# A change to a kernel

A Trainium2 kernel in raw Bass. Each change is traced through the code before it is run; then its result is given, and at the end why.

## The inputs

From the reference program:

~~~python
kernel_name = 'mk_gnn_preln_d4_gnn_r8_78c9fd'
~~~

The reference program's inputs, by name, type and shape:

~~~text
x: float32 [6250, 64]
src: int32 [206250]
dst: int32 [206250]
edge_type_16: int32 [206250]
edge_type_32: int32 [206250]
edge_weight: float32 [206250]
L1_gnn_beta: float32 [2]
L2_gnn_weight: float32 [16, 64, 64]
L3_gnn_basis: float32 [30, 64, 64]
L3_gnn_coeff: float32 [32, 30]
L3_gnn_self_weight: float32 [64, 64]
L3_gnn_bias: float32 [64]
~~~

## The kernel

This version passes the check below. Parts that the changes do not touch are left out, as marked.

~~~python
import concourse.bass as bass
from concourse import mybir
from contextlib import ExitStack
F32 = mybir.dt.float32
BF16 = mybir.dt.bfloat16
I32 = mybir.dt.int32
ALU = mybir.AluOpType
ACT = mybir.ActivationFunctionType
AX = mybir.AxisListType.X
P = 128
ITEMS = 6
RING = 6
# ... lines 13 to 15 left out
D = 64
ROW = D + 1
FIELDS = 6
# ... lines 19 to 24 stand in the diff
    def __init__(self, nodes, edges, rel_a, rel_b, bases):
        self.nodes, self.edges = nodes, edges
        self.rel_a, self.rel_b, self.bases = rel_a, rel_b, bases
        self.blocks = -(-nodes // P)
        self.last = nodes - (self.blocks - 1) * P
        self.lanes, self.cols = P, -(-edges // P)
        self.full, self.rest = edges // self.cols, edges % self.cols
        self.stage = max(c for c in range(1, 27) if self.cols % (2 * c) == 0)
        self.stages = self.cols // (2 * self.stage)
        ends = [min(3, self.stages), min(8, self.stages)]
        while ends[-1] < self.stages:
# ... lines 36 to 42 stand in the diff
        self.items = self.groups * ITEMS
        self.banks = -(-self.blocks // PER_BANK)
        assert self.blocks == self.banks * PER_BANK and self.banks < 8
        assert all((b * 37) >> 8 == b // PER_BANK for b in range(self.blocks))
        assert self.last < P, "a row behind the last node serves the padding"
class At:
    def __init__(self, rnd, slot, ring=RING):
        self.turn, self.part = rnd, slot // RING
        self.rnd = rnd * (ring // RING) + self.part if ring > RING else rnd
        self.slot = slot % RING
        self.two, self.three = slot % 2, slot % 3
        self.g = rnd * ring + slot
def gnn_program(nc, x, src, dst, type_a, type_b, weight, beta, w_a, basis, coeff, w_self, bias, out):
    pl = Plan(x.shape[0], src.shape[0], w_a.shape[0], coeff.shape[0], basis.shape[0])
    NB, LANES, COLS, NI, NG = pl.blocks, pl.lanes, pl.cols, pl.items, pl.groups
# ... lines 58 to 67 left out
    FULL_TURNS = NI // P
    locals_ = scratch("locals_", ((FULL_TURNS + 1) * P * P,), BF16)
    ctx = ExitStack()
    with ctx:
        def sb(name, shape, dt=F32):
            return ctx.enter_context(nc.sbuf_tensor(name, shape, dt))
        def sem(name):
            return ctx.enter_context(nc.semaphore(name))
        WCOLS = (pl.rel_a + pl.rel_b + 1) * D
        ZW = max(8 * COLS, 2 * NB * D + NB * ROW + (RING + 2) * ITEMS * ROW,
                 2 * NB * D + WCOLS)
# ... lines 79 to 85 stand in the diff
        src_c, dst_c, typ_c = zcol(0, I32), zcol(1, I32), zcol(2, I32)
        wgt_c, pos_c, tmp_c, run_c = zcol(3), zcol(5), zcol(6), zcol(7)
        bin_c, hot_c = zcol(4, BF16)[:, 0:COLS], zcol(4, BF16)[:, COLS:2 * COLS]
        tmp_i, run_i = zcol(6, I32), zcol(7, I32)
        out_w, in_w, key_f, out_exp = zcol(5), zcol(7), zcol(4), zcol(3)
# ... lines 91 to 99 stand in the diff
        pdi = pd[:, 0:NI * FIELDS].rearrange("p (n f) -> p n f", f=FIELDS)
        pdf = pd[:, 0:NI * FIELDS].bitcast(F32).rearrange("p (n f) -> p n f", f=FIELDS)
        basis_sb = pd[0:pl.bases, 0:D * D].bitcast(F32)
        relw_sb = pd[0:pl.rel_b, D * D:2 * D * D].bitcast(F32)
        o = 0
        x_sb = Z[:, o:o + NB * D].rearrange("p (b f) -> p b f", f=D)
        o += NB * D
        h_sb = Z[:, o:o + NB * D].rearrange("p (b f) -> p b f", f=D)
# ... lines 108 to 115 left out
        msg = Z[:, o:o + 2 * ITEMS * ROW].rearrange("p (s j f) -> p s j f", s=2, j=ITEMS)
# ... lines 117 to 121 left out
        pen_t = Z[:, NB * D:NB * D + RING * ITEMS * P // 2].bitcast(BF16).rearrange("p (s c) -> p s c", s=RING)
# ... lines 123 to 130 left out
        msg_d = pay_d[:, o:o + 3 * ITEMS * ROW].bitcast(F32).rearrange("p (s j f) -> p s j f", s=3, j=ITEMS)
# ... lines 132 to 135 left out
        WIDE = 512
        CHUNKS = -(-NI // WIDE)
        iota = sb("iota", [P, WIDE])
# ... lines 139 to 142 left out
        before = sb("before", [P, P])
        ones = sb("ones", [P, P])
        ones_b = sb("ones_b", [P, P], BF16)
        zeros = sb("zeros", [P, P])
# ... lines 147 to 164 left out
        block_of, place_of = Z[0:1, COLS:COLS + NI].bitcast(I32), Z[32:33, COLS:COLS + NI].bitcast(I32)
        packs = sb("packs", [33, NI // 2], I32)
        blocks, places = (packs[0:1, 0:NI // 3], ITEMS // 3), (packs[32:33, 0:NI // 2], ITEMS // 2)
        fresh = sb("fresh", [P, NI])
        idx = sb("idx", [P, RING, ITEMS], I32)
        hot_t = sb("hot_t", [P, RING, ITEMS, P], BF16)
        local_t = hot_t.rearrange("p s j e -> p (s j e)")[:, 0:(FULL_TURNS + 1) * P].rearrange("p (c l) -> p c l", l=P)
        less_ident_b = sb("less_ident_b", [P, P], BF16)
        less_lane = sb("less_lane", [P, 1])
# ... lines 174 to 181 stand in the diff
        keep = sb("keep", [P, RING, ITEMS])
        reached = hot_t[0:NB, :, :, :].rearrange("p s j n -> p (s j n)")
        shifted = sb("shifted", [P, 2, ITEMS])
        run_max = sb("run_max", [P, NB])
        out_sum = sb("out_sum", [P, NB])
        col_a = sb("col_a", [P, NB])
        col_b = sb("col_b", [P, NB])
        col_c = sb("col_c", [P, NB])
        h_parts = sb("h_parts", [P, 2, 4 * D], BF16)
        h_rest = sb("h_rest", [P, 2, D])
# ... lines 192 to 201 stand in the diff
        def by_bank(a):
            return a.rearrange("p (a b) f -> p a b f", b=PER_BANK)
        p_cnt, p_col, p_turn = prow[:, 0, :], prow[:, 1, :], prow[:, :, 0:P].bitcast(BF16)
# ... lines 205 to 208 left out
        pads_made, pads_stored = sem("pads_made"), sem("pads_stored")
# ... lines 210 to 214 left out
        scattered = [sem("scattered0"), sem("scattered1")]
        scatters_started = sem("scatters_started")
        bins_loaded_d = sem("bins_loaded_d")
# ... lines 218 to 224 stand in the diff
        dve_step = sem("dve_step")
        dve_asks_act, act_answers = sem("dve_asks_act"), sem("act_answers")
        table_made, table_stored = sem("table_made"), sem("table_stored")
# ... lines 228 to 231 left out
        blk_turned, ht_kept = sem("blk_turned"), sem("ht_kept")
# ... lines 233 to 236 left out
        idx_ready = sem("idx_ready")
        gathers_started = sem("gathers_started")
        gathered = [sem(f"gathered{s}") for s in range(RING)]
        local_turned, local_kept, local_stored = sem("local_turned"), sem("local_kept"), sem("local_stored")
# ... lines 241 to 246 stand in the diff
        msg_made, summed, added, part_added = sem("msg_made"), sem("summed"), sem("added"), sem("part_added")
        def done(n):
            return n + 1 + CREDIT
        EDGE, AGNN, PLAIN = "edge", "agnn", "plain"
        class Pass:
            def __init__(self, kind, every, gather, own, column=0, table=None):
                self.kind, self.column, self.table = kind, column, table
                self.every = every * NG
# ... lines 255 to 264 left out
        def block_at(at, j):
            three = at.known[j // 3]
            one = (three & 255, (three >> 8) & 255, three >> 16)[j % 3]
            return one.with_bounds(min_val=0, max_val=NB - 1)
        def place_at(at, j):
            two = at.known[j // 2]
            one = (two & 4095, two >> 12)[j % 2]
            return one.with_bounds(min_val=0, max_val=(pl.banks - 1) * 512 + (PER_BANK - 1) * ROW)
        def run_pass(eng, steps, table=None, wanted=0, count=NG, ring=RING):
            low, high = min(o for o, _ in steps), max(o for o, _ in steps)
            first = -low
            rounds = (count - high - first) // ring
            def read(start, n):
                per = table[1]
                return nc.values_load_multi_w_load_instructions(
                    table[0][:, bass.ds(start * per, n * per)], engines=[eng.engine], min_val=0, max_val=2 ** 24 - 1,
                    skip_runtime_bounds_check_because="numbers of blocks or places in PSUM, packed")[1]
            def edge(turns):
                base = max(turns.start + wanted, 0)
                n = min(turns.stop - 1 + wanted, count - 1) - base + 1
                known = read(base, n) if table is not None and n > 0 else ()
                for i in turns:
                    for off, step in steps:
                        g = i + off
                        if 0 <= g < count:
                            at = At(g // ring, g % ring, ring)
                            if table is not None and off == wanted:
                                at.known = known[(g - base) * table[1]:(g - base + 1) * table[1]]
                            step(at)
            edge(range(-high, first))
            with eng.Fori(0, rounds) as t:
                for k in range(ring):
                    if table is not None and k % PART == 0:
                        known = read(t * ring + (first + k + wanted), PART)
                    for off, step in steps:
                        g = first + k + off
                        at = At(t + g // ring, g % ring, ring)
                        if table is not None and off == wanted:
                            at.known = known[k % PART * table[1]:(k % PART + 1) * table[1]]
                        step(at)
            rest = range(first + ring * rounds, count - low)
            for i in range(0, len(rest), PART):
                edge(rest[i:i + PART])
# ... lines 308 to 317 left out
        def copy_piece(eng, copy, k, at, c):
# ... lines 319 to 321 left out
            copy(stg[:, slot, :], pbig[:, bank(k, at, c), :]).then_inc(chunk_kept[c], 1)
        LOCAL_TURNS = -(-(FULL_TURNS + (NI % P > 0)) // 4)
# ... lines 324 to 329 left out
        def _(sp):
            for s in chunk_stored:
                sp.sem_inc(s, 1)
            for s in chunk_kept:
                sp.sem_inc(s, 2)
            whole = pl.full * COLS
            sp.wait_ge(tails_made, 1)
            for to, given, loaded in ((wgt_c, weight, loaded_w), (dst_c, dst, loaded_dst), (src_c, src, loaded_src),
                                      (typ_c, type_a, loaded_types), (typ_b, type_b, loaded_types)):
                laned = given[0:whole].rearrange("(p c) -> p c", c=COLS)
                for start, end in LANE_CUTS:
                    sp.dma_start(to[start:end, :], laned[start:end, :]).then_inc(loaded, 16)
                if pl.rest:
                    sp.dma_start(to[pl.full:P, 0:pl.rest], given[whole:].unsqueeze(0)).then_inc(loaded, 16)
            if pl.rest:
                sp.dma_start(wgt_c[pl.full:P, pl.rest:COLS], weight[0:COLS - pl.rest].unsqueeze(0)).then_inc(loaded_w, 16)
            sp.dma_start(basis_sb, basis.rearrange("b i o -> b (i o)")).then_inc(loaded_basis, 16)
            sp.dma_start(coeff_t[:, :], coeff.rearrange("r b -> b r"), allow_slow_non_contiguous=True).then_inc(loaded_basis, 16)
            sp.dma_start(bias_sb[:, :], bias.unsqueeze(0).to_broadcast([P, D])).then_inc(loaded_small, 16)
            sp.dma_start(beta_sb[:, :], beta.unsqueeze(0).to_broadcast([P, 2])).then_inc(loaded_small, 16)
            sp.wait_ge(relw_kept, 8)
            sp.dma_start(rel_w.rearrange("r i o -> r (i o)"), relw_sb).then_inc(relw_stored, 16)
            sp.wait_ge(pads_made, 1)
            sp.dma_start(bins_dst.rearrange("(p n) f -> p (n f)", p=P), pd[:, 0:NI * FIELDS]).then_inc(pads_stored, 16)
            def stage(n, s):
                sp.dma_start(slot_d[0:LANES, s, :, :], payd[:, bass.ds((n * 2 + s) * CH, CH), :]).then_inc(staged[s], 16)
            for part, end in enumerate(pl.ends):
                sp.wait_ge(pay_ready, part + 1)
# ... lines 358 to 361 left out
                with sp.Fori(0, end - first) as t:
                    for s in range(2):
                        sp.wait_ge(scattered[s], (t + first) * (16 * CH))
# ... lines 365 to 370 stand in the diff
            if NI % P:
                sp.dma_start(locals_[FULL_TURNS * P * P:NI * P].rearrange("(n l) -> n l", l=P),
                             local_t[0:NI % P, FULL_TURNS, :]).then_inc(local_stored, 16)
            sp.wait_ge(local_stored, LOCAL_STORES)
            def chunk(own, c, s, size):
                sp.wait_ge(pen_made, done(own + (c - 1) * RING - 1))
                sp.dma_start(local_row[:, s, 0:size], locals_[bass.ds(c * CHUNK, size)].unsqueeze(0).to_broadcast([P, size])).then_inc(local_loaded[s], 16)
            for k in (1, 2):
                own = p_agnn[k - 1].own
                sp.wait_ge(pen_made, done(own - 1))
                for s in range(2):
                    sp.dma_start(local_row[:, s, :], locals_[s * CHUNK:(s + 1) * CHUNK].unsqueeze(0).to_broadcast([P, CHUNK])).then_inc(local_loaded[s], 16)
                sp.wait_ge(table_made, k + 1)
                sp.dma_start(tables[k].rearrange("(b p) f -> p b f", p=P), tab).then_inc(table_stored, 16)
# ... lines 385 to 389 left out
            for k, table in enumerate((table_a, table_b)):
                view = table.rearrange("(b p r) f -> b p (r f)", p=P, b=NB)
                def store(at):
                    for c in range(PER[k]):
                        slot = at.slot * PER[k] + c
                        sp.wait_ge(chunk_kept[c], CB[k][c] + at.g + 3)
                        sp.dma_start(view[at.g, :, c * 512:(c + 1) * 512], stg[:, slot, :]).then_inc(chunk_stored[slot], 16)
                run_pass(sp, [(0, store)], count=NB, ring=2)
            sp.wait_ge(out_made, 1)
            sp.dma_start(out[0:FULL * P, :].rearrange("(b p) f -> p b f", p=P), x_sb[:, 0:FULL, :]).then_inc(out_stored, 16)
            if FULL < NB:
                sp.dma_start(out[FULL * P:, :], x_sb[0:pl.last, FULL, :]).then_inc(out_stored, 16)
            sp.wait_ge(out_stored, 16 * (1 + (FULL < NB)))
        @block.gpsimd
        def _(pool):
            pool.sem_inc(gathers_started, CREDIT)
# ... lines 406 to 416 left out
            pool.wait_ge(pads_stored, 16)
            with pool.Fori(0, pl.stages) as t:
                for s in range(2):
                    pool.wait_ge(staged[s], (t + 1) * 16)
                    pool.sem_inc(scatters_started, 1)
                    for c in range(CH):
                        nc.gpsimd.indirect_dma_start(
                            bins_dst, bass.IndirectOffsetOnAxis(ap=slot_d[0:LANES, s, c, FIELDS:FIELDS + 1], axis=0),
                            slot_d[0:LANES, s, c, 0:FIELDS], None).then_inc(scattered[s], 16)
            def gather(ps_):
                used = msg_made if ps_.scaled else summed
                width = ROW if ps_.softmax else D
                def fetch(at):
                    n = ps_.gather + at.g
                    u = at.g + (ps_.gather if ps_.scaled else ps_.every)
                    pool.wait_ge(idx_ready, done(n))
                    pool.wait_ge(used, done(u - RING))
                    pool.sem_inc(gathers_started, 1)
                    for j in range(ITEMS):
                        nc.gpsimd.indirect_dma_start(
                            rows[:, at.slot, j, 0:width], None, ps_.table,
                            bass.IndirectOffsetOnAxis(ap=idx[:, at.slot, j:j + 1], axis=0)).then_inc(gathered[at.slot], 16)
                run_pass(pool, [(0, fetch)])
            for k, ps_ in enumerate([p_edge] + p_agnn):
                pool.wait_ge(table_stored, 16 * (k + 1))
                gather(ps_)
            for k, ps_ in enumerate(p_plain):
                for slot in range(2 * PER[k]):
                    pool.wait_ge(chunk_stored[slot], 16 * (stores_before(k, slot) + blocks_of(slot // PER[k])) + 1)
# ... lines 446 to 452 stand in the diff
            nc.scalar.activation(paydf[:, :, 3], tmp_c, ACT.Exp, scale=0.5)
            nc.scalar.activation(out_exp, out_w, ACT.Exp).then_inc(exps_made, 1)
            for k in range(8):
                act.wait_ge(relw_made, k + 1)
                nc.scalar.copy(relw_sb[:, k * 512:(k + 1) * 512], pbig[0:pl.rel_b, k % 4, :]).then_inc(relw_kept, 1)
# ... lines 458 to 462 left out
            def work(ps_):
                e, own = ps_.every, ps_.own
                def rows_wanted(at):
                    act.wait_ge(gathered[at.slot], ps_.gathers(at) * (16 * ITEMS))
                    nc.scalar.copy(idx[:, at.slot, :], pdi[:, bass.ds(at.g * ITEMS, ITEMS), ps_.column]).then_inc(idx_ready, 1)
                def penalty(at):
                    act.wait_ge(local_loaded[at.part], 16 * (own // NG * LOADS[at.part] + at.turn + 1))
                    act.wait_ge(spread, done(own + at.g - RING))
                    nc.scalar.activation(pen_t[:, at.slot, :], local_row[:, at.part, at.slot * ITEMS * P:(at.slot + 1) * ITEMS * P],
                                         ACT.Abs, bias=less_lane[:, 0:1], scale=BIG).then_inc(pen_made, 1)
                def narrow_hots(at):
                    act.wait_ge(pen_made, done(own + at.g))
                    act.wait_ge(edge_max, done(own + at.g - RING))
                    nc.scalar.activation(hot_t[:, at.slot, :, :].rearrange("p j e -> p (j e)"), pen_t[:, at.slot, :], ACT.Relu,
                                         bias=ones[:, 0:1], scale=-1.0 / BIG).then_inc(hot_t_made, 1)
                def wide_hots(at):
                    act.wait_ge(dst_rows, done(own + at.g - 2))
                    nc.scalar.activation(hot_32[:, at.two, :, :].rearrange("p j e -> p (j e)"), pen_t[:, at.slot, :], ACT.Relu,
                                         bias=ones[:, 0:1], scale=-1.0 / BIG).then_inc(hot_32_made, 1)
# ... lines 482 to 488 stand in the diff
                def factors(at):
                    act.wait_ge(fallen, done(own + at.g))
                    act.wait_ge(added, done(own + at.g - RING))
                    nc.scalar.activation(keep[:, at.slot, :], fall[:, at.two, :], ACT.Exp, scale=-1.0).then_inc(keep_made, 1)
                def scores_rounded(at):
                    act.wait_ge(spread, done(own + at.g - 2))
                    act.wait_ge(scored, done(own + at.g))
                    nc.scalar.copy(score_b[:, at.two, :], score[:, at.three, :]).then_inc(scored_b, 1)
# ... lines 497 to 505 left out
            def build(k):
                def turned_kept(at):
                    act.wait_ge(blk_turned, done(k * NB + at.g))
                    act.wait_ge(chunk_made[PER[k] - 1], done(CB[k][-1] + at.g - 2))
                    nc.scalar.copy(ht[:, at.slot, :], p_turn[:, at.slot, :]).then_inc(ht_kept, 1)
# ... lines 511 to 517 left out
            if FULL < NB:
                act.dma_start(x_sb[0:pl.last, FULL, :], x[FULL * P:, :]).then_inc(x_loaded, 16)
# ... lines 520 to 540 left out
            work(p_plain[0])
            root(col_a[:, :])
            build(1)
# ... lines 544 to 550 stand in the diff
            def link(ins):
                steps[0] += 1
                ins.then_inc(dve_step, 1)
                dve.wait_ge(dve_step, steps[0])
# ... lines 555 to 580 left out
            dve.wait_ge(loaded_w, EACH + 16 * (pl.rest > 0))
            link(v.tensor_scalar(tmp_c, wgt_c, -1.0, None, ALU.mult))
            v.reduce_max(extremes[:, 0:1], wgt_c, AX)
            v.reduce_max(extremes[:, 1:2], tmp_c, AX).then_inc(extremes_made, 1)
# ... lines 585 to 658 left out
            for start, end in zip([0] + pl.ends, pl.ends):
                cut = slice(start * 2 * CH, end * 2 * CH)
                with dve.Fori(0, NB) as b:
# ... lines 662 to 664 left out
                    v.tensor_tensor_scan(run_c[:, cut], hot_c[:, cut], hot_c[:, cut], run_from, ALU.add, ALU.bypass).then_inc(dve_step, 1)
                    dve.wait_ge(dve_step, linked(b, 5, 2))
                    v.tensor_tensor(tmp_c[:, cut], hot_c[:, cut], run_c[:, cut], ALU.mult).then_inc(dve_step, 1)
                    v.tensor_scalar(run_from, run_c[:, cut.stop - 1:cut.stop], 1.0, None, ALU.mult).then_inc(dve_step, 1)
                    dve.wait_ge(dve_step, linked(b, 5, 4))
                    v.tensor_tensor(pos_c[:, cut], pos_c[:, cut], tmp_c[:, cut], ALU.add).then_inc(dve_step, 1)
# ... lines 671 to 683 left out
            for c in range(CHUNKS):
                link(v.tensor_scalar(first_col[:, c:c + 1], p_col[0:NB, 0:1], float(-c * WIDE), None, ALU.add))
                n = min(WIDE, NI - c * WIDE)
                last = v.tensor_scalar(reached[:, c * WIDE:c * WIDE + n], iota[0:NB, 0:n], first_col[:, c:c + 1], None, ALU.is_ge)
            last.then_inc(reached_made, 1)
# ... lines 689 to 699 left out
            link(v.scalar_tensor_tensor(out=blocks[0], in0=by_3[:, :, 1], scalar=256.0, in1=by_3[:, :, 0], op0=ALU.mult, op1=ALU.add))
            v.scalar_tensor_tensor(out=places[0], in0=by_2[:, :, 1], scalar=4096.0, in1=by_2[:, :, 0], op0=ALU.mult, op1=ALU.add)
            link(v.scalar_tensor_tensor(out=blocks[0], in0=by_3[:, :, 2], scalar=65536.0, in1=blocks[0], op0=ALU.mult, op1=ALU.add))
            v.memset(fresh[:, 0:1], -BIG)
            link(v.tensor_scalar(fresh[:, 1:NI], fresh[:, 1:NI], -BIG, None, ALU.mult))
            v.engine_nop().then_inc(blocks_ready, 1)
            link(v.tensor_scalar(tmp_i, src_c, 7, None, ALU.arith_shift_right))
# ... lines 707 to 725 stand in the diff
            def layer_norm():
                link(v.reduce_sum(col_a[:, :], x_sb[:, :, :], AX))
                link(v.tensor_scalar(col_a[:, :], col_a[:, :], 1.0 / D, None, ALU.mult))
                link(v.tensor_tensor(h_sb[:, :, :], x_sb[:, :, :], bc(col_a[:, :]), ALU.subtract))
                link(v.tensor_tensor(sq[:, :, :], h_sb[:, :, :], h_sb[:, :, :], ALU.mult))
                link(v.reduce_sum(col_a[:, :], sq[:, :, :], AX))
                ask(v.tensor_scalar(col_a[:, :], col_a[:, :], 1.0 / D, LN_EPS, ALU.mult, ALU.add))
# ... lines 733 to 735 left out
            def agnn_table(k):
# ... lines 737 to 740 left out
                v.tensor_scalar(tab[:, :, D], col_a[:, :], beta_sb[:, k:k + 1], None, ALU.mult)
                v.tensor_copy(tab[:, :, 0:D], h_sb[:, :, :]).then_inc(table_made, 1)
                link(v.tensor_tensor(unit[:, :, :], h_sb[:, :, :], bc(col_a[:, :]), ALU.mult))
                v.engine_nop().then_inc(units_made, 1)
            def clear_sums():
                v.memset(run[:, :], -BIG)
# ... lines 747 to 763 stand in the diff
                    v.tensor_tensor(prod[:, at.two, :, :], rows[:, at.slot, :, 0:D], p_row[:, at.two, :, :],
                                    ALU.mult).then_inc(multiplied, 1)
                def dot_products(at):
                    dve.wait_ge(multiplied, done(ps_.own + at.g))
                    v.reduce_sum(dot[:, at.two, :], prod[:, at.two, :, :], AX).then_inc(dotted, 1)
                def scores(at):
                    dve.wait_ge(dotted, done(ps_.own + at.g))
                    v.tensor_tensor(score[:, at.three, :], dot[:, at.two, :], rows[:, at.slot, :, D], ALU.mult).then_inc(scored, 1)
# ... lines 772 to 778 stand in the diff
                def new_maxima(at):
                    o = at.slot * ITEMS
                    dve.wait_ge(group_max, done(own + at.g))
                    v.tensor_tensor_scan(run[:, o:o + ITEMS], items(fresh, at), gmax[:, at.two, :], run_at(at, -1),
                                         ALU.add, ALU.max).then_inc(max_made, 1)
                def rises(at):
                    o = at.slot * ITEMS
                    dve.wait_ge(max_made, done(own + at.g))
                    if at.slot == 0:
                        v.tensor_tensor(rise[:, at.three, 0:1], run_at(at, -1), run_at(at, 0), ALU.subtract)
                        v.tensor_tensor(rise[:, at.three, 1:ITEMS], run[:, o:o + ITEMS - 1], run[:, o + 1:o + ITEMS],
                                        ALU.subtract).then_inc(risen, 1)
                    else:
                        v.tensor_tensor(rise[:, at.three, :], run[:, o - 1:o + ITEMS - 1], run[:, o:o + ITEMS],
                                        ALU.subtract).then_inc(risen, 1)
                def less_maxima(at):
                    dve.wait_ge(edge_max, done(own + at.g))
                    v.tensor_tensor(shifted[:, at.two, :], score[:, at.three, :], p_max[:, 0:ITEMS], ALU.subtract).then_inc(shift_made, 1)
# ... lines 797 to 807 stand in the diff
                def sum_of(j):
                    def one_sum(at):
                        if j == 0:
                            dve.wait_ge(summed, done(e + at.g))
                            dve.wait_ge(keep_made, done(own + at.g))
# ... lines 813 to 816 left out
                        v.scalar_tensor_tensor(out=of_block, in0=of_block, scalar=keep[:, at.slot, j:j + 1],
                                               in1=p_items[:, j * ROW:(j + 1) * ROW], op0=ALU.mult,
                                               op1=ALU.add).then_inc(added if j == ITEMS - 1 else part_added, 1)
# ... lines 820 to 833 left out
            def build(k):
                def split(at):
                    n, two = k * NB + at.g, at.slot
                    four = h_parts[:, two, :].rearrange("p (q f) -> p q f", f=D)
                    dve.wait_ge(blk_turned, done(n - 2))
                    v.tensor_scalar(four[:, 0:3:2, :], h_sb[:, at.g, :].unsqueeze(1).to_broadcast([P, 2, D]), 1.0, None,
                                    ALU.mult).then_inc(blk_high, 1)
                    dve.wait_ge(blk_high, done(n))
                    v.tensor_tensor(h_rest[:, two, :], h_sb[:, at.g, :], four[:, 0, :], ALU.subtract).then_inc(blk_less, 1)
                    dve.wait_ge(blk_less, done(n))
                    v.tensor_copy(four[:, 1, :], h_rest[:, two, :]).then_inc(blk_mid, 1)
                    dve.wait_ge(blk_mid, done(n))
                    v.tensor_tensor(four[:, 3, :], h_rest[:, two, :], four[:, 1, :], ALU.subtract).then_inc(blk_split, 1)
# ... lines 847 to 849 left out
                def self_sums(at):
                    dve.wait_ge(self_made, done(at.g))
                    v.tensor_tensor(x_sb[:, at.g, :], x_sb[:, at.g, :], p_sum[:, 0:D], ALU.add).then_inc(self_added, 1)
# ... lines 853 to 865 left out
            v.tensor_tensor(tab_0, h_sb[:, :, :], bc(col_a[:, :]), ALU.mult).then_inc(table_made, 1)
            dve.wait_ge(bins_loaded_d, 16)
            for b in range(LOCAL_TURNS):
                dve.wait_ge(local_turned, b + 1)
                whole = min(4, FULL_TURNS - 4 * b)
                last = v.tensor_copy(local_t[:, 4 * b:4 * b + whole, :], p_sum[:, 0:whole * P].rearrange("p (c l) -> p c l", l=P)) if whole else None
                if NI % P and whole < 4:
                    last = v.tensor_copy(local_t[0:NI % P, FULL_TURNS, :], p_sum[0:NI % P, whole * P:(whole + 1) * P])
                last.then_inc(local_kept, 1)
            work(p_edge)
            link(v.tensor_scalar(by_bank(col_a[:, :].unsqueeze(2)), sums_7[:, :, :, D:ROW], 1e-30, None, ALU.max))
            ask(v.engine_nop())
            link(v.reciprocal(col_a[:, :], col_a[:, :]))
            link(v.tensor_tensor(by_bank(sq), sums_7[:, :, :, 0:D], by_bank(bc(col_a[:, :])), ALU.mult))
            link(v.tensor_tensor(x_sb[:, :, :], x_sb[:, :, :], sq, ALU.add))
            layer_norm()
            dve.wait_ge(loaded_small, 32)
            for k in range(2):
# ... lines 884 to 888 left out
                link(v.scalar_tensor_tensor(out=h_sb[:, :, :], in0=acc[:, :, 0:D], scalar=0.0, in1=bc(col_a[:, :]),
                                            op0=ALU.max, op1=ALU.mult))
            link(v.tensor_tensor(x_sb[:, :, :], x_sb[:, :, :], h_sb[:, :, :], ALU.add))
            layer_norm()
            build(0)
            v.memset(rows[:, :, :, D], 1.0).then_inc(ones_set, 1)
            work(p_plain[0])
            link(v.tensor_tensor(by_bank(x_sb), by_bank(x_sb), sums_7[:, :, :, 0:D], ALU.add))
            layer_norm()
            link(v.tensor_tensor(x_sb[:, :, :], x_sb[:, :, :], bias_sb[:, :].unsqueeze(1).to_broadcast([P, NB, D]), ALU.add))
            build(1)
            work(p_plain[1])
            link(v.tensor_scalar(by_bank(col_a[:, :].unsqueeze(2)), sums_7[:, :, :, D:ROW], 1.0, None, ALU.max))
            link(v.reciprocal(col_a[:, :], col_a[:, :]))
            link(v.tensor_tensor(by_bank(sq), sums_7[:, :, :, 0:D], by_bank(bc(col_a[:, :])), ALU.mult))
            v.tensor_tensor(x_sb[:, :, :], x_sb[:, :, :], sq, ALU.add).then_inc(out_made, 1)
        @block.tensor
        def _(pe):
            for s in (dst_rows, spread, edge_max, summed, blk_turned, self_made, *chunk_made):
                pe.sem_inc(s, CREDIT)
            mm = nc.tensor.matmul
            pe.wait_ge(consts_made, 1)
            pe.wait_ge(extremes_made, 1)
            for k in range(2):
                last = mm(p_max[0:1, k * P:(k + 1) * P], extremes[:, k:k + 1], ident[:, :], start=True, stop=True)
            last.then_inc(extremes_turned, 1)
            pe.wait_ge(wide_made, 1)
            mm(p_max[:, 2 * P:2 * P + 1], ones[0:1, :], spread_of[0:1, 0:1], start=True, stop=True).then_inc(guard_spread, 1)
# ... lines 917 to 919 left out
            with pe.If(is_wide == 1):
                with pe.Fori(0, 2 * NB) as b:
                    pe.wait_ge(cand_made, b + 1)
                    mm(p_max[:, 0:P], cand[:, :], ident[:, :], start=True, stop=True).then_inc(cand_turned, 1)
# ... lines 924 to 934 left out
            mm(p_cnt[0:LANES, 0:NB], before[0:LANES, 0:LANES], lane_bin[0:LANES, :], start=True, stop=True)
            mm(p_cnt[:, 64:64 + NB], ones[0:LANES, :], lane_bin[0:LANES, :], start=True, stop=True).then_inc(offsets_made, 1)
            pe.wait_ge(first_made, 1)
            mm(p_col[0:NB, 0:1], bin_first[0:1, :], ones[0:1, 0:1], start=True, stop=True).then_inc(first_col_made, 1)
            pe.wait_ge(reached_made, 1)
            for c in range(CHUNKS):
# ... lines 941 to 955 stand in the diff
                    pe.wait_ge(hot_32_made, done(own + at.g))
                    pe.wait_ge(multiplied, done(own + at.g - 2))
                    for j in range(ITEMS):
                        of_block = unit[:, bass.ds(block_at(at, j), 1), :].rearrange("p b f -> p (b f)")
                        last = mm(p_row[:, at.two, j, :], hot_32[:, at.two, j, :], of_block, start=True, stop=True)
# ... lines 961 to 973 stand in the diff
                def maxima_of_edges(at):
                    pe.wait_ge(hot_t_made, done(own + at.g))
                    pe.wait_ge(shift_made, done(own + at.g - 1))
                    pe.wait_ge(max_made, done(own + at.g))
                    for j in range(ITEMS):
                        k = at.slot * ITEMS + j
                        last = mm(p_max[:, j:j + 1], hot_t[:, at.slot, j, :], run[:, k:k + 1], start=True, stop=True)
                    last.then_inc(edge_max, 1)
                def sums_per_item(at):
# ... lines 983 to 988 stand in the diff
                    last.then_inc(summed, 1)
                def sums_per_node(at):
                    pe.wait_ge(hot_f_direct, done(own + at.g))
                    if ps_.scaled:
                        pe.wait_ge(msg_made, done(ps_.gather + at.g))
                    else:
                        pe.wait_ge(gathered[at.slot], (ps_.gathers(at) + 1) * (16 * ITEMS))
                    for j in range(ITEMS):
                        given = msg_d[:, at.three, j, :] if ps_.scaled else rows[:, at.slot, j, :]
                        last = mm(node_sums[:, bass.ds(place_at(at, j), ROW)], hot_d[:, at.three, j, :], given, start=False, stop=False)
                    last.then_inc(summed, 1)
# ... lines 1000 to 1002 left out
                else:
# ... lines 1004 to 1008 left out
                    for a in range(pl.banks):
                        last = mm(ps[:, a, :], zeros[0:1, :], iota[0:1, :], start=False, stop=True)
                    last.then_inc(sums_closed, 1)
            def build(k):
                first_col_of = (0, pl.rel_a * D)[k]
                def turn_blocks(at):
                    pe.wait_ge(blk_split, done(k * NB + at.g))
                    for q in range(2):
                        last = nc.tensor.transpose(p_turn[:, at.slot, q * P:(q + 1) * P], h_parts[:, at.slot, q * P:(q + 1) * P], ident_b[:, :])
                    last.then_inc(blk_turned, 1)
                def product(to, at, col, n):
                    for part, q in enumerate((0, 0, 1)):
                        last = mm(to, ht[:, at.slot, q * P:(q + 1) * P], w_parts[:, part, col:col + n],
                                  start=part == 0, stop=part == 2)
                    return last
                def products(at):
                    pe.wait_ge(ht_kept, done(k * NB + at.g))
                    if k == 1:
                        pe.wait_ge(self_added, done(at.g - 1))
                        product(p_sum[:, 0:D], at, WCOLS - D, D).then_inc(self_made, 1)
                    for c in range(PER[k]):
                        pe.wait_ge(chunk_kept[c], CB[k][c] + at.g + 3 - BANKS[k])
                        product(pbig[:, bank(k, at, c), :], at, first_col_of + c * 512, 512).then_inc(chunk_made[c], 1)
# ... lines 1032 to 1036 left out
            for b in range(LOCAL_TURNS):
                if b:
                    pe.wait_ge(local_kept, b)
                for c in range(4 * b, min(4 * b + 4, FULL_TURNS + (NI % P > 0))):
                    n = min(P, NI - c * P)
                    last = nc.tensor.transpose(p_sum[0:n, c % 4 * P:(c % 4 + 1) * P], pdf[:, c * P:c * P + n, 1], ident[:, :])
# ... lines 1043 to 1071 left out
~~~

## The check

Each version is built for the chip and then run in the instruction-level simulator with its race detector on. The run must end, and the outputs must be finite and agree with the reference within bounds. A version can fail by a data race, a semaphore race, a deadlock, NaN or inf, wrong values, a read of memory that it has not written, or a refusal by the build. The simulator fills memory that was never written with NaN and refuses most reads of bytes that still belong to an earlier tile.

## Change 1, to the kernel above

~~~diff
--- before.py
+++ after.py
@@ -19,6 +19,7 @@
 PER_BANK = 7
 BIG = float(2 ** 100)
 LN_EPS = 1e-5
+TURNS = 4
 NORM_EPS = 1e-12
 RANGE = 40.0
 class Plan:
@@ -36,7 +37,7 @@
             ends.append(min(ends[-1] + 12, self.stages))
         self.ends = sorted(set(ends))
         assert self.ends[0] > 1
-        self.piece = max(c for c in range(1, 7) if self.cols % c == 0)
+        self.piece = max(c for c in range(1, 14) if self.cols % c == 0)
         slots = self.lanes * self.cols
         most = (slots + self.blocks * (P - 1)) // P
         self.groups = -(-most // ITEMS)
@@ -79,7 +80,7 @@
         Z = sb("Z", [P, ZW])
         pay_d = sb("pay_d", [P, max(COLS * (FIELDS + 1), NB * ROW + max(NB * D + CHUNK, 8 * 512))], I32)
         PC = pl.piece
-        weights = sb("weights", [P, max(3 * WCOLS // 2, COLS + 2 * PC * (P + NB))])
+        weights = sb("weights", [P, max(3 * WCOLS // 2, COLS)])
         pd = sb("pd", [P, max(NI * FIELDS, 2 * D * D)], I32)
         def zcol(k, dt=F32):
             return Z[0:LANES, k * COLS:(k + 1) * COLS].bitcast(dt) if dt != F32 else Z[0:LANES, k * COLS:(k + 1) * COLS]
@@ -91,9 +92,13 @@
         payd = pay_d[0:LANES, 0:COLS * (FIELDS + 1)].rearrange("p (c f) -> p c f", f=FIELDS + 1)
         paydf = pay_d[0:LANES, 0:COLS * (FIELDS + 1)].bitcast(F32).rearrange("p (c f) -> p c f", f=FIELDS + 1)
         typ_b = weights[0:LANES, 0:COLS].bitcast(I32)
-        o = COLS + 2 * PC * P
-        low_hot = weights[0:LANES, COLS:o].rearrange("p (s c n) -> p s c n", s=2, c=PC)
-        high_exp = weights[0:LANES, o:o + 2 * PC * NB].rearrange("p (s c n) -> p s c n", s=2, c=PC)
+        o = TURNS * (PC * P // 2)
+        low_hot = pd[:, 0:o].bitcast(BF16).rearrange("p (s c n) -> p s c n", s=TURNS, c=PC)
+        even = PC * 3 * NB + PC * 3 * NB % 2
+        parted = pd[:, o:o + TURNS * even // 2].bitcast(BF16).rearrange("p (s m) -> p s m", s=TURNS)
+        o += TURNS * even // 2
+        assert o + 2 * PC * NB <= NI * FIELDS
+        exp_3 = Z[:, COLS:COLS + 3 * COLS // 2].bitcast(BF16).rearrange("p (k c) -> p k c", k=3)
         low_c, high_c = hot_c, bin_c
         item_tmp = Z[:, 6 * COLS:6 * COLS + NI]
         slot_d = sb("slot_d", [P, 2, CH, FIELDS + 1], I32)
@@ -174,8 +179,6 @@
         score = sb("score", [P, 3, ITEMS])
         score_b = sb("score_b", [P, 2, ITEMS], BF16)
         prod = sb("prod", [P, 2, ITEMS, D])
-        dot = sb("dot", [P, 2, ITEMS])
-        gmax = sb("gmax", [P, 2, ITEMS])
         run = sb("run", [P, RING * ITEMS], BF16)
         rise = sb("rise", [P, 3, ITEMS])
         fall = sb("fall", [P, 2, ITEMS])
@@ -192,10 +195,17 @@
         ht = sb("ht", [P, 2, 2 * P], BF16)
         ps = ctx.enter_context(nc.psum_tensor("ps", [P, 8, 512], F32))
         pbig, prow, p_max, p_sum = ps[:, 0:4, :], ps[:, 4:6, :], ps[:, 6, :], ps[:, 7, :]
-        p_v = pbig.rearrange("p (s a) c -> p s a c", s=2)
+        p_v = pbig[:, 0:2, :]
+        numbers_2, numbers_7 = ps[:, 2, 0:P], ps[:, 7, 0:P]
+        dot = ps[:, 2, P:P + 2 * ITEMS].rearrange("p (s j) -> p s j", s=2)
+        gmax = ps[:, 2, P + 2 * ITEMS:P + 4 * ITEMS].rearrange("p (s j) -> p s j", s=2)
+        p_factor = ps[:, 7, P:P + 3 * ITEMS].rearrange("p (s j) -> p s j", s=3)
+        p_exp = ps[:, 3, 0:2 * ITEMS].rearrange("p (s j) -> p s j", s=2)
         HALF = ITEMS // 2
         p_row = prow[:, :, 0:ITEMS * D].rearrange("p s (j f) -> p s j f", j=ITEMS)
         p_items = p_sum
+        high_hot = pbig.rearrange("p (s a) c -> p s (a c)", s=2)[:, :, 0:PC * NB].rearrange("p s (c b) -> p s c b", c=PC)
+        iota_ps = ps[:, 6, 0:P]
         node_sums = ps[:, 0:pl.banks, :].rearrange("p a c -> p (a c)")
         sums_7 = ps[:, 0:pl.banks, 0:PER_BANK * ROW].rearrange("p a (b f) -> p a b f", f=ROW)
         block_ps = pbig.rearrange("p a c -> p (a c)")
@@ -218,7 +228,8 @@
         x_cleared, x_loaded = sem("x_cleared"), sem("x_loaded")
         extremes_made, extremes_turned, wide_made, guard_spread = sem("extremes_made"), sem("extremes_turned"), sem("wide_made"), sem("guard_spread")
         less_guard, exps_made, tails_made = sem("less_guard"), sem("exps_made"), sem("tails_made")
-        high_made, piece_made, piece_used, out_summed = sem("high_made"), sem("piece_made"), sem("piece_used"), sem("out_summed")
+        exps_split, high_made, piece_made, piece_used, out_summed = sem("exps_split"), sem("high_made"), sem("piece_made"), sem("piece_used"), sem("out_summed")
+        iota_spread = sem("iota_spread")
         wide_set, masked, joined, numbered, reduced = sem("wide_set"), sem("masked"), sem("joined"), sem("numbered"), sem("reduced")
         cand_made, cand_turned, block_max_made, node_max_spread, node_max_kept = sem("cand_made"), sem("cand_turned"), sem("block_max_made"), sem("node_max_spread"), sem("node_max_kept")
         taken, numbered_2, lessened = sem("taken"), sem("numbered_2"), sem("lessened")
@@ -241,6 +252,7 @@
         local_loaded = [sem("local_loaded0"), sem("local_loaded1")]
         hot_t_made, hot_32_made, pen_made, fallen = sem("hot_t_made"), sem("hot_32_made"), sem("pen_made"), sem("fallen")
         hot_f_made, hot_f_direct = sem("hot_f_made"), sem("hot_f_direct")
+        factor_kept, mass_made = sem("factor_kept"), sem("mass_made")
         dst_rows, multiplied, dotted, scored, scored_b = sem("dst_rows"), sem("multiplied"), sem("dotted"), sem("scored"), sem("scored_b")
         spread, group_max, max_made, risen = sem("spread"), sem("group_max"), sem("max_made"), sem("risen")
         keep_made, edge_max, shift_made, exp_made = sem("keep_made"), sem("edge_max"), sem("shift_made"), sem("exp_made")
@@ -365,6 +377,7 @@
                         stage(t + first, s)
             for s in range(2):
                 sp.wait_ge(scattered[s], pl.stages * 16 * CH)
+            sp.wait_ge(out_summed, 1)
             sp.dma_start(pd[:, 0:NI * FIELDS], bins_dst.rearrange("(p n) f -> p (n f)", p=P)).then_inc(bins_loaded_d, 16)
             sp.wait_ge(local_kept, LOCAL_TURNS)
             sp.dma_start(locals_[0:FULL_TURNS * P * P].rearrange("(c n l) -> n c l", n=P, l=P), local_t[:, 0:FULL_TURNS, :]).then_inc(local_stored, 16)
@@ -446,7 +459,7 @@
                 gather(ps_)
         @block.scalar
         def _(act):
-            for s in (idx_ready, hot_t_made, hot_32_made, pen_made, fallen, scored_b, keep_made, exp_made, ht_kept):
+            for s in (idx_ready, hot_t_made, hot_32_made, pen_made, fallen, scored_b, keep_made, exp_made, mass_made, ht_kept):
                 act.sem_inc(s, CREDIT)
             act.wait_ge(less_guard, 1)
             nc.scalar.activation(paydf[:, :, 2], in_w, ACT.Exp)
@@ -482,7 +495,8 @@
                 def exponentials(at):
                     act.wait_ge(shift_made, done(own + at.g))
                     act.wait_ge(summed, done(e + at.g - 2))
-                    nc.scalar.activation(msg[:, at.two, :, D], shifted[:, at.two, :], ACT.Exp).then_inc(exp_made, 1)
+                    nc.scalar.activation(p_exp[:, at.two, :], shifted[:, at.two, :], ACT.Exp).then_inc(exp_made, 1)
+                    nc.scalar.activation(msg[:, at.two, :, D], shifted[:, at.two, :], ACT.Exp).then_inc(mass_made, 1)
                 def falls(at):
                     act.wait_ge(risen, done(own + at.g))
                     nc.scalar.activation(fall[:, at.two, :], rise[:, at.three, :], ACT.Relu, scale=-1.0).then_inc(fallen, 1)
@@ -544,7 +558,7 @@
             work(p_plain[1])
         @block.vector
         def _(dve):
-            for s in (hot_f_made, hot_f_direct, multiplied, dotted, scored, group_max, max_made, risen,
+            for s in (factor_kept, hot_f_made, hot_f_direct, multiplied, dotted, scored, group_max, max_made, risen,
                       shift_made, msg_made, added, blk_high, blk_less, blk_mid, blk_split, self_added):
                 dve.sem_inc(s, CREDIT)
             steps = [0]
@@ -707,19 +721,30 @@
             link(v.tensor_copy(high_c, tmp_i))
             link(v.tensor_scalar(tmp_i, src_c, 127, None, ALU.bitwise_and))
             link(v.tensor_copy(low_c, tmp_i))
+            rest = tmp_i.bitcast(F32)
+            link(v.tensor_copy(exp_3[:, 0, :], out_exp))
+            link(v.tensor_tensor(rest, out_exp, exp_3[:, 0, :], ALU.subtract))
+            link(v.tensor_copy(exp_3[:, 1, :], rest))
+            link(v.tensor_tensor(exp_3[:, 2, :], rest, exp_3[:, 1, :], ALU.subtract))
+            dve.wait_ge(pads_stored, 16)
+            dve.wait_ge(iota_spread, 1)
             def piece(at):
                 cols = bass.ds(at.g * PC, PC)
                 dve.wait_ge(piece_used, at.g + 1)
-                v.tensor_tensor(high_exp[:, at.slot, :, :], iota[0:LANES, 0:NB].unsqueeze(1).to_broadcast([LANES, PC, NB]),
-                                high_c[:, cols].unsqueeze(2).to_broadcast([LANES, PC, NB]), ALU.is_equal).then_inc(high_made, 1)
-                v.tensor_tensor(low_hot[:, at.slot, :, :], iota[0:LANES, 0:P].unsqueeze(1).to_broadcast([LANES, PC, P]),
-                                low_c[:, cols].unsqueeze(2).to_broadcast([LANES, PC, P]), ALU.is_equal)
+                v.tensor_tensor(high_hot[:, at.two, :, :], iota_ps[:, 0:NB].unsqueeze(1).to_broadcast([P, PC, NB]),
+                                high_c[:, cols].unsqueeze(2).to_broadcast([P, PC, NB]), ALU.is_equal).then_inc(high_made, 1)
+                v.tensor_tensor(low_hot[:, at.slot, :, :], iota_ps[:, 0:P].unsqueeze(1).to_broadcast([P, PC, P]),
+                                low_c[:, cols].unsqueeze(2).to_broadcast([P, PC, P]), ALU.is_equal)
                 dve.wait_ge(high_made, at.g + 1)
-                v.tensor_tensor(high_exp[:, at.slot, :, :], high_exp[:, at.slot, :, :],
-                                out_exp[:, cols].unsqueeze(2).to_broadcast([LANES, PC, NB]), ALU.mult).then_inc(piece_made, 1)
-            run_pass(dve, [(0, piece)], count=COLS // PC, ring=2)
+                v.tensor_tensor(parted[:, at.slot, 0:PC * 3 * NB].rearrange("p (c k b) -> p c k b", c=PC, k=3),
+                                high_hot[:, at.two, :, :].unsqueeze(2).to_broadcast([P, PC, 3, NB]),
+                                exp_3[:, :, cols].rearrange("p k c -> p c k").unsqueeze(3).to_broadcast([P, PC, 3, NB]),
+                                ALU.mult).then_inc(piece_made, 1)
+            run_pass(dve, [(0, piece)], count=COLS // PC, ring=TURNS)
             dve.wait_ge(out_summed, 1)
             link(v.tensor_copy(out_sum[:, :], p_sum[:, 0:NB]))
+            for k in range(1, 3):
+                link(v.tensor_tensor(out_sum[:, :], p_sum[:, k * NB:(k + 1) * NB], out_sum[:, :], ALU.add))
             v.memset(x_sb[:, :, :], 0.0).then_inc(x_cleared, 1)
             def bc(col, n=D):
                 return col.unsqueeze(2).to_broadcast([P, NB, n])
@@ -747,17 +772,20 @@
                 link(v.memset(acc[:, :, :], 0.0))
             def work(ps_):
                 e, own = ps_.every, ps_.own
+                link(v.tensor_copy(numbers_2 if ps_.softmax else numbers_7, iota[:, 0:P]))
                 def items(a, at):
                     return a[:, bass.ds(at.g * ITEMS, ITEMS)]
                 def one_hots(at):
                     nodes = items(ps_.local, at).unsqueeze(2).to_broadcast([P, ITEMS, P])
-                    every = iota[:, 0:P].unsqueeze(1).to_broadcast([P, ITEMS, P])
+                    every = (numbers_2 if ps_.softmax else numbers_7).unsqueeze(1).to_broadcast([P, ITEMS, P])
                     if ps_.softmax:
                         dve.wait_ge(summed, done(e + at.g - 2))
                         v.tensor_tensor(hot_f[:, at.two, :, :], every, nodes, ALU.is_equal).then_inc(hot_f_made, 1)
                     else:
                         dve.wait_ge(summed, done(e + at.g - 3))
                         v.tensor_tensor(hot_d[:, at.three, :, :], every, nodes, ALU.is_equal).then_inc(hot_f_direct, 1)
+                    if ps_.kind == EDGE:
+                        v.tensor_copy(p_factor[:, at.three, :], items(pdf[:, :, 3], at)).then_inc(factor_kept, 1)
                 def multiply(at):
                     dve.wait_ge(gathered[at.slot], (ps_.gathers(at) + 1) * (16 * ITEMS))
                     dve.wait_ge(dst_rows, done(ps_.own + at.g))
@@ -772,7 +800,7 @@
                 def group_maxima(at):
                     dve.wait_ge(spread, done(own + at.g))
                     v.reduce_max(gmax[:, at.two, :].rearrange("p (a j) -> p a j", a=2),
-                                 p_v[:, at.two, :, 0:HALF * P].rearrange("p a (j e) -> p a j e", j=HALF), AX).then_inc(group_max, 1)
+                                 p_v[:, :, 0:HALF * P].rearrange("p a (j e) -> p a j e", j=HALF), AX).then_inc(group_max, 1)
                 def run_at(at, k):
                     k = (at.slot * ITEMS + k) % (RING * ITEMS)
                     return run[:, k:k + 1]
@@ -797,11 +825,12 @@
                 def messages(at):
                     if ps_.softmax:
                         dve.wait_ge(exp_made, done(own + at.g))
-                        to, factor = msg[:, at.two, :, :], msg[:, at.two, :, D]
+                        to, factor = msg[:, at.two, :, :], p_exp[:, at.two, :]
                     else:
                         dve.wait_ge(gathered[at.slot], (ps_.gathers(at) + 1) * (16 * ITEMS))
                         dve.wait_ge(summed, done(e + at.g - 3))
-                        to, factor = msg_d[:, at.three, :, :], items(pdf[:, :, 3], at)
+                        to, factor = msg_d[:, at.three, :, :], p_factor[:, at.three, :]
+                        dve.wait_ge(factor_kept, done(at.g))
                         v.tensor_copy(to[:, :, D], items(pdf[:, :, 2], at))
                     v.tensor_tensor(to[:, :, 0:D], rows[:, at.slot, :, 0:D],
                                     factor.unsqueeze(2).to_broadcast([P, ITEMS, D]), ALU.mult).then_inc(msg_made, 1)
@@ -941,15 +970,17 @@
                 n = min(WIDE, NI - c * WIDE)
                 last = mm(pbig[:, c, 0:n], ones_b[0:NB, :], reached[:, c * WIDE:c * WIDE + n], start=True, stop=True)
             last.then_inc(block_made, 1)
-            pe.sem_inc(piece_used, 2)
-            mm(p_sum[:, 0:NB], ones[:, :], zeros[:, 0:NB], start=True, stop=False)
+            pe.sem_inc(piece_used, TURNS)
+            mm(iota_ps, ones[0:1, :], iota[0:1, 0:P], start=True, stop=True).then_inc(iota_spread, 1)
+            mm(p_sum[:, 0:3 * NB], zeros[0:1, :], iota[0:1, 0:3 * NB], start=True, stop=False)
             def sum_piece(at):
                 pe.wait_ge(piece_made, at.g + 1)
                 for c in range(PC):
-                    last = mm(p_sum[:, 0:NB], low_hot[:, at.slot, c, :], high_exp[:, at.slot, c, :], start=False, stop=False)
+                    last = mm(p_sum[:, 0:3 * NB], low_hot[:, at.slot, c, :], parted[:, at.slot, c * 3 * NB:(c + 1) * 3 * NB],
+                              start=False, stop=False)
                 last.then_inc(piece_used, 1)
-            run_pass(pe, [(0, sum_piece)], count=COLS // PC, ring=2)
-            mm(p_sum[:, 0:NB], ones[:, :], zeros[:, 0:NB], start=False, stop=True).then_inc(out_summed, 1)
+            run_pass(pe, [(0, sum_piece)], count=COLS // PC, ring=TURNS)
+            mm(p_sum[:, 0:3 * NB], zeros[0:1, :], iota[0:1, 0:3 * NB], start=False, stop=True).then_inc(out_summed, 1)
             def work(ps_):
                 e, own = ps_.every, ps_.own
                 def rows_of_destinations(at):
@@ -961,13 +992,13 @@
                     last.then_inc(dst_rows, 1)
                 def spread_scores(at):
                     pe.wait_ge(pen_made, done(own + at.g))
-                    pe.wait_ge(group_max, done(own + at.g - 2))
+                    pe.wait_ge(group_max, done(own + at.g - 1))
                     pe.wait_ge(scored_b, done(own + at.g))
                     for a in range(2):
-                        mm(p_v[:, at.two, a, 0:HALF * P], less_ident_b[:, :], pen_t[:, at.slot, a * HALF * P:(a + 1) * HALF * P],
+                        mm(p_v[:, a, 0:HALF * P], less_ident_b[:, :], pen_t[:, at.slot, a * HALF * P:(a + 1) * HALF * P],
                            start=True, stop=False)
                         for j in range(HALF):
-                            last = mm(p_v[:, at.two, a, j * P:(j + 1) * P],
+                            last = mm(p_v[:, a, j * P:(j + 1) * P],
                                       score_b[:, at.two, a * HALF + j:a * HALF + j + 1].to_broadcast([P, P]),
                                       ident_b[:, :], start=False, stop=j == HALF - 1)
                     last.then_inc(spread, 1)
@@ -983,6 +1014,7 @@
                     pe.wait_ge(added, done(own + at.g - 1))
                     pe.wait_ge(hot_f_made, done(own + at.g))
                     pe.wait_ge(msg_made, done(ps_.gather + at.g))
+                    pe.wait_ge(mass_made, done(own + at.g))
                     for j in range(ITEMS):
                         last = mm(p_items[:, j * ROW:(j + 1) * ROW], hot_f[:, at.two, j, :], msg[:, at.two, j, :],
                                   start=True, stop=True)
~~~

### Trace

1. Hunks in order.
 - `TURNS = 4` is added, and `self.piece` may now reach 13.
 - The second term in the size of `weights` shrinks to `COLS`. `low_hot` (BF16, four slots) and the new `parted` move into `pd`. `exp_3` is laid over `Z[:, COLS:2.5*COLS]`.
 - `dot` and `gmax` leave SBUF for PSUM bank 2.
 - `p_v` loses its slot index (banks 0, 1). `numbers_2` is in bank 2, `numbers_7` and `p_factor` in bank 7, `p_exp` in bank 3, `high_hot` in banks 0-3, `iota_ps` in bank 6.
 - Semaphores `exps_split` (never used), `iota_spread`, `factor_kept` and `mass_made` are added.
 - SP waits `out_summed` before it reloads `pd`.
 - ACT writes the exponentials twice, to `p_exp` and to `msg[..., D]`.
 - DVE splits `out_exp` in three parts, has a new `piece`, sums three slices, copies the lane numbers to PSUM and fills `p_factor`.
 - PE spreads `iota`, sums `3 * NB` columns, waits `group_max` of g-1 and waits `mass_made`.

2. Storage of `low_hot` and `parted`. `pd` first holds the basis, then the pads that SP stores with `.then_inc(pads_stored, 16)`. DVE waits `dve.wait_ge(pads_stored, 16)` before the first `piece`, so the stored bytes are read out. The reload now follows `sp.wait_ge(out_summed, 1)`, and `out_summed` is on PE's last matmul, which completes after every read of `low_hot` and `parted`. Does the new wait close a cycle? `out_summed` needs the pieces, which need `pads_stored` (earlier on SP) and `pay_ready`-side DVE work, also earlier in DVE order. SP's own staging needs scatters and `pay_ready`. No cycle is visible. The size is guarded by `assert o + 2 * PC * NB <= NI * FIELDS`.

3. `exp_3` covers `dst_c`, half of `typ_c` and `block_of`/`place_of`. The packed numbers are taken before `blocks_ready`, and the copies into `exp_3` come later on DVE behind linked steps. `out_exp` is column 3, `low_c` and `high_c` column 4, `rest` column 6; none overlaps columns 1 to 2.5. `COLS` is even because `self.cols % (2 * c) == 0`, so the BF16 view splits evenly. The wait on `exps_made` is not printed; the old `piece` read `out_exp` at this place with no wait of its own among the lines the diff shows, so the wait stands above.

4. Arithmetic of the split. Part 0 is `out_exp` rounded to BF16, the remainder is exact in fp32, part 1 is the remainder rounded, and part 2 is what is left: three times eight bits cover fp32. Each is multiplied by 0 or 1, so nothing is lost. `parted` is laid out `(c k b)`, and PE takes `c * 3 * NB:(c + 1) * 3 * NB`, so column `k * NB + b` holds part k. DVE adds slices 1 and 2 to the copy of slice 0. The values agree.

5. Loop of pieces, ring 4. PE gives 4 credits. g=0 waits 1, g=3 waits 4, g=4 waits 5, which is piece 0 consumed; slot 0 is then free. In the middle, g=9 has slot 1 and waits 10, so piece 5 is consumed. The remainder runs through `edge(rest...)` with the same g. `At` with ring 4 gives `part` 0 and `slot` g%4, and `two` alternates since 4 is even. `high_hot` has only two slots: g+2 writes what the multiply of g read. Both are on DVE, a strict FIFO, and the wait on `high_made` for g+1 is met by an instruction behind that multiply. Closed.

6. Operands of the piece. `iota_ps` is PSUM and `high_c` SBUF; `high_hot` is PSUM and `exp_3` SBUF. On the Trainium skill's PSUM page, VectorE may take one tensor input from PSUM and must write 4-byte elements there: `high_hot` is F32, while `low_hot` and `parted` are SBUF. Banks: DVE uses 0-3 and 6, PE accumulates in 7. `iota_ps` is written once, before `iota_spread`, which DVE waits for. ACT's `relw` copies out of banks 0-3 end before `pads_stored`, through `relw_kept` at 8 on SP. The zero-opening matmul has `zeros[0:1, :]` and all 128 partitions, `start=True`, over `3 * NB` columns, at most 147 with fewer than 8 banks of 7 blocks.

7. `p_sum` after the pieces. DVE now reads it three times before `x_cleared`; PE later transposes into bank 7. The wait that guards this is in lines 1032 to 1036, left out. The old version needed such an order too, but whether it covers the second and third read cannot be seen.

8. Lane numbers. For passes without softmax `node_sums` uses banks 0 to at most 6, so bank 7 is DVE's alone; the preceding `local_t` copies and `self_sums` waited for PE's last writes there. For softmax passes `p_v` is 0-1, `prow` 4-5, `p_max` 6, `p_items` 7, so bank 2 (`numbers_2`, `dot`, `gmax`) is touched by DVE only. `build(0)` writes bank 2 only behind `blk_split`, later in DVE order. The scan takes `gmax` from PSUM and `fresh` from SBUF; legal.

9. `p_v` with one buffer. `spread(g)` waits `group_max` of g-1, made by the only reader. The starting credit covers g=0. Could it deadlock? It would need DVE to reach `group_maxima(g-1)` only behind something PE does after `spread_scores(g)`. The step lists are left out; the printed waits show no such chain.

10. `p_factor`. `one_hots(g)` writes slot g%3 and increments `factor_kept`; `messages(g)` waits `done(at.g)`. DVE both writes and waits, so `one_hots(g)` must precede `messages(g)`; the list is unseen. Reuse at g+3 follows `summed(g)`, which waited `msg_made(g)`. `factor_kept` counts in the edge pass only, which starts at 0, so `done(at.g)` is right.

11. `p_exp` and `mass_made`. ACT writes slot g%2 after `summed(g-2)`, which implies `msg_made(g-2)`: the slot was read. PE waits `mass_made` before taking column D, while DVE writes columns 0:D, disjoint bytes. Two questions stay. ACT writing `p_exp` for g+1 and DVE reading g share bank 3, and the skill warns that such accesses collide by bank and quadrant, not by address. ACT's write waits `shift_made(g+1)`, so it is ordered if `messages(g)` stands before `less_maxima(g+1)` on DVE.

12. `shifted` is also read by the second activation, which `exp_made(g)` no longer covers. The write for g+2 is safe through `exp_made(g+1)` if `messages(g+1)` comes before `less_maxima(g+2)`, the same condition; or through `summed(g)`, which waits `mass_made`, if `one_hots(g+2)` comes first. One pipeline order therefore closes both, and it is in the left-out lists.

13. Weighing. No printed line yields a fault; sizes, values, credits and operands agree. The riskiest new access is ACT's write of `p_exp` in bank 3 beside DVE's read, closed by `act.wait_ge(shift_made, done(own + at.g))` under the likely step order. Forecast: it passes, and if not, a race or bank conflict on `p_exp` or `shifted` would be met first.

Verdict before the run: it passes the check (chance of passing: 68 in 100).

### Result

The version failed with a data race.

~~~text
RaceCondition: Single-core race (core 0)
WRITE(ps) without proper synchronization with prior op READ(ps) which is DVE instruction #1530, but this WRITE is only synchronized with DVE instructions through #1529.
Prior Instruction I-4275 : DVE TensorCopy wait:S[local_turned]>=4 out=[dt.bfloat16@hot_t_set+1536:[[4608, 126], [1, 128]]] in=[dt.float32@ps_set+3584:[[4096, 126], [1, 128]]]  update:S[local_kept]++1
Current Instruction I-4276 : DVE TensorCopy out=[dt.float32@ps_set+3584:[[4096, 128], [1, 128]]] in=[dt.float32@iota_set:[[512, 128], [1, 128]]]  update:S[dve_step]++1
~~~

## Trying a fix

The prior operation is DVE's read of `p_sum` into `local_t[0:NI % P, FULL_TURNS, :]`: PSUM offset 3584 is 7 * 512, bank 7, with 126 rows. It waits `local_turned` at 4 and increments `local_kept`. The current write is `link(v.tensor_copy(numbers_7, iota[:, 0:P]))`, which change 1 put at the head of `work`, on the same 128 columns. No DVE wait stands between them; `link` waits only after its own write. Earlier turns are ordered through PE's wait on `local_kept`, the last is not. Step 8 claimed PE's writes were waited for, but missed DVE's own read. A repair can wait for the last `local_kept`. The same slip stands before `work(p_plain[1])`: the last `self_sums` reads `p_sum[:, 0:D]` and signals only `self_added`; unless a left-out line waits, `numbers_7` overwrites it unordered.

~~~diff
--- before.py
+++ after.py
@@ -902,4 +902,5 @@
                     last = v.tensor_copy(local_t[0:NI % P, FULL_TURNS, :], p_sum[0:NI % P, whole * P:(whole + 1) * P])
                 last.then_inc(local_kept, 1)
+            dve.wait_ge(local_kept, LOCAL_TURNS)
             work(p_edge)
             link(v.tensor_scalar(by_bank(col_a[:, :].unsqueeze(2)), sums_7[:, :, :, D:ROW], 1e-30, None, ALU.max))
@@ -927,4 +928,5 @@
             link(v.tensor_tensor(x_sb[:, :, :], x_sb[:, :, :], bias_sb[:, :].unsqueeze(1).to_broadcast([P, NB, D]), ALU.add))
             build(1)
+            dve.wait_ge(self_added, done(NB - 1))
             work(p_plain[1])
             link(v.tensor_scalar(by_bank(col_a[:, :].unsqueeze(2)), sums_7[:, :, :, D:ROW], 1.0, None, ALU.max))
~~~

`local_kept` receives one increment per turn, so `LOCAL_TURNS` covers the last read. `self_added` starts with its credit and gets one increment per block, so `done(NB - 1)` is exactly its final count. Both waits concern earlier DVE instructions, so neither can deadlock. The other `work` calls likely follow linked steps. The remaining risk is a fault hidden so far in the passes, such as `p_exp`, `shifted` or the single `p_v`, whose step order is not printed. Chance of passing: 82 in 100.

The patched version passed the check.

The run confirms the wait on `local_kept`: the race is gone and no second fault showed; the patched version was not run on a chip. The patch cures the fault and keeps the whole change. DVE gives up starting the `numbers_7` copy while its last `local_t` read is in flight. The wait on `self_added` was not tested alone and rests partly on left-out lines, so it is not proven necessary.

## Why change 1 failed

The rule that decides the case, as the message shows it, is that program order on DVE does not order a write after a read in this check; the read's own semaphore, or that of a later DVE compute instruction, must be waited for, directly or through another engine's wait, or an explicit drain must stand between them. Before the change no printed DVE line wrote bank 7 at this place, so the read needed no DVE wait. Harm on a chip is unclear: the Trainium skill's VectorE page measures stale same-engine reads after writes, which is another order of accesses than this one.

The trace in hindsight. Step 8 went wrong: "bank 7 is DVE's alone; the preceding `local_t` copies and `self_sums` waited for PE's last writes there". It checked only PE against DVE and assumed that two DVE instructions in program order need nothing more. Step 13's "No printed line yields a fault" falls with it, and the race met first was not on `p_exp` or `shifted`; in the patched version the check found none there. The `link` helper, with its wait after each step, and the `high_made` and `dotted` waits between DVE instructions show that the kernel itself orders DVE against DVE.

Step 6 is incomplete: its account of the `relw` copies holds, but it leaves later users of those banks, such as the `block_made` matmuls into `pbig`, unexamined.

Step 5 closed `high_hot` on "DVE, a strict FIFO", which is issue order. Its second ground is the one that holds: the wait on `high_made` in `piece(g+1)` is met by a comparison behind the multiply of g, and the message counts DVE instructions "through" an index, so that wait covers the multiply too. `piece_used` gives no order here: `piece(g+2)` waits g+3, and with four credits that covers pieces only through g-2.

To carry over. When an added DVE instruction overwrites bytes that an earlier DVE instruction reads, look between them for an explicit drain or a DVE wait that covers the read: on its own semaphore, on that of a later DVE compute instruction, or through another engine that waited for one of these. Program order on the engine did not satisfy this check.
